# A change to a kernel

A Trainium2 kernel in raw Bass. Each change is traced through the code before it is run; then its result is given, and at the end why.

## The inputs

From the reference program:

~~~python
kernel_name = 'mk_conv_preact_d2_conv_nhwc64_r2_83c83b'
~~~

The reference program's inputs, by name, type and shape:

~~~text
x: float32 [32, 64, 32, 32]
L0_conv_qkv_w: float32 [64, 192]
L0_conv_qkv_b: float32 [192]
L0_conv_proj_w: float32 [64, 64]
L0_conv_proj_b: float32 [64]
L0_conv_meta_w1: float32 [2, 128]
L0_conv_meta_b1: float32 [128]
L0_conv_meta_w2: float32 [128, 4]
L0_conv_meta_b2: float32 [4]
L0_conv_tau: float32 [4]
L0_conv_ln1_g: float32 [64]
L0_conv_ln1_b: float32 [64]
L0_conv_ln2_g: float32 [64]
L0_conv_ln2_b: float32 [64]
L0_conv_ffn_w1: float32 [64, 256]
L0_conv_ffn_b1: float32 [256]
L0_conv_ffn_w2: float32 [256, 64]
L0_conv_ffn_b2: float32 [64]
L1_conv_conv_w: float32 [16, 64]
L1_conv_W1: float32 [448, 448]
L1_conv_b1: float32 [448]
L1_conv_W2: float32 [448, 448]
L1_conv_b2: float32 [448]
L1_conv_out_w: float32 [64, 7]
~~~

## The kernel

This version passes the check below. Parts that the changes do not touch are left out, as marked.

~~~python
from contextlib import ExitStack
import numpy as np
import concourse.bass as bass
from concourse import mybir
F32 = mybir.dt.float32
U32 = mybir.dt.uint32
ALU = mybir.AluOpType
ACT = mybir.ActivationFunctionType
X = mybir.AxisListType.X
B, C, H, W = 32, 64, 32, 32
PAIRS = B // 2
PIX = H * W
WS, SHIFT, HEADS = 8, 4, 4
DH = C // HEADS
TOK = WS * WS
UNITS = 2 * PAIRS
COLS = 512
# ... lines 18 to 20 left out
META = 128
SPAN = 2 * WS - 1
NORM_FLOOR = 1e-18
HALVES = ((0, 64), (64, 128))
# ... lines 25 to 27 left out
TOP = 6
OC = C // 10 + 1
INDIM = TOP * C + TOK
MT = INDIM // 4
OUTDIM = TOK * OC
def after(eng, sem, count, limit=None):
    if isinstance(count, int):
        if limit is not None:
            count = min(count, limit)
        if count <= 0:
            return
    eng.wait_ge(sem, count)
def there(index, limit):
    return not isinstance(index, int) or 0 <= index < limit
def build(nc, x, qkv_w, proj_w, meta_w1, meta_b1, meta_w2, meta_b2, ffn_w1, ffn_b1, ffn_w2,
          conv_w, mlp_w1, mlp_b1, mlp_w2, mlp_b2, out_w, c_vecs, c_consts, c_rel, c_mask, c_iota,
          rec_dram, bias_dram, out):
    with ExitStack() as whole:
        def sb(stack, name, shape, dt=F32):
            return stack.enter_context(nc.sbuf_tensor(name, shape, dt))
        def ps(stack, name, shape):
            return stack.enter_context(nc.psum_tensor(name, shape, F32))
        def sem(stack, name):
            return stack.enter_context(nc.semaphore(name))
# ... lines 52 to 55 left out
        ident, sum_image, spread_all, spread_even, spread_odd, spread_image = (
# ... lines 57 to 67 left out
        def gather_pieces(j):
            for wi in range(2):
                r = 16 * j + WS * wi + SHIFT
                rows = [(r, 0, WS)] if r + WS <= H else [(r, 0, H - r), (0, H - r, WS)]
# ... lines 72 to 79 left out
        def group_norm(stage, raw, dst, arrived, rstd_ps):
# ... lines 81 to 88 left out
            def sum_rows(eng, bank, src):
                for e in range(2):
                    for g in range(4):
                        at = 128 * (2 * g + e)
# ... lines 93 to 180 left out
        with ExitStack() as stage:
# ... lines 182 to 205 left out
            hid = sb(stage, "hid", [META, SPAN * SPAN])
# ... lines 207 to 209 left out
            hid_ps = ps(stage, "hid_ps", [128, COLS])
# ... lines 211 to 230 left out
            def bias_scalar(act):
# ... lines 232 to 237 left out
                for qx in range(WS):
                    first = WS - 1 - qx
                    last = act.activation(by_dy[:, :, qx], by_dist[:, :, first:first + WS], ACT.Copy)
                last.then_inc(by_dy_ready, 1)
            def bias_spread(act):
                act.wait_ge(by_dy_ready, 1)
                for qy in range(WS):
                    first = WS - 1 - qy
# ... lines 246 to 275 left out
            with nc.Block() as block:
# ... lines 277 to 285 left out
                def _(act):
                    act.preload_act_table_set(EXP_LN)
                    for dst, src in meta_loads:
                        act.dma_start(dst, src).then_inc(meta_in, 16)
# ... lines 290 to 294 left out
                def _(pool):
                    pool.memset(wv[:, :], 0.0).then_inc(zeroed, 1)
                    pool.wait_ge(zeroed, 1)
                    for dst, src in loads:
                        pool.dma_start(dst, src).then_inc(w_in, 16)
# ... lines 300 to 303 left out
                def _(dve):
                    links = [0]
                    def link(ins):
                        links[0] += 1
                        ins.then_inc(chain, 1)
                        dve.wait_ge(chain, links[0])
# ... lines 310 to 339 left out
        with ExitStack() as stage:
            s = {k: sem(stage, k) for k in (
# ... lines 342 to 362 left out
            forward_zero = sem(stage, "forward_zero")
            def rows(n):
# ... lines 365 to 380 left out
            def values(pe, p):
                if there(p, PAIRS):
                    pe.wait_ge(s["k_out"], 2 * p + 2)
                    for j in range(2):
                        for n in range(4):
                            cols = slice(128 * n, 128 * (n + 1))
# ... lines 387 to 415 left out
            def score(pe, p, q):
                if there(p, PAIRS):
# ... lines 418 to 421 left out
                    for i, m, w in WINDOWS:
                        at = slice(TOK * (4 * i + 2 * m + w), TOK * (4 * i + 2 * m + w + 1))
# ... lines 424 to 427 left out
                    last.then_inc(s["scores"], 1)
# ... lines 429 to 436 left out
            def mix(pe, p, a):
                if there(p, PAIRS):
                    pe.wait_ge(s["exped"], 8 * p + 4 * a + 4)
                    if a == 0:
                        if there(p + 1, PAIRS):
                            pe.wait_ge(s["queries"], 2 * (p + 1) + 2)
                        else:
                            pe.wait_ge(s["normed"], 2 * (p - 2) + 2)
                    else:
                        pe.wait_ge(s["heads"], 2 * p + 1)
                        if there(p + 2, PAIRS):
                            pe.wait_ge(s["q_out"], 2 * (p + 2) + 2)
                    for i, m, w in WINDOWS:
                        at = 4 * i + 2 * m + w
                        for j in range(2):
                            for hp in range(2):
                                pe.matmul(b_ps[0][rows(2 * j + hp), TOK * at:TOK * (at + 1)], vd[p % 2][:, WIN * j + at, a, hp],
                                          pt[a][2 * hp + j][:, 2 * i + m, TOK * w:TOK * (w + 1)], start=True, stop=True)
                    for j in range(2):
                        for hp in range(2):
                            last = pe.matmul(b_ps[1][rows(2 * j + hp), :], ones, pt[a][2 * hp + j][:, :, :],
                                             start=True, stop=True)
                    last.then_inc(s["mixed"], 1)
# ... lines 460 to 492 left out
            def copy_keys(act, p, a):
                if there(p, PAIRS):
                    act.wait_ge(s["k_ps"], p + 1)
                    after(act, s["keys_odd"], 2 * (p - 1) + a + 1)
                    act.activation(k_sb[a][:, :], a_ps[a][:, :], ACT.Identity, bias=bk).then_inc(s["k_out"], 1)
            def copy_queries(act, p, a):
                if there(p, PAIRS):
                    act.wait_ge(s["q_ps"], p + 1)
                    after(act, s["queries"], 2 * (p - 1) + a + 1)
                    act.activation(q_sb[a][:, :], b_ps[a][:, :], ACT.Identity, bias=bq).then_inc(s["q_out"], 1)
            def norm_log(act, p):
                if there(p, PAIRS):
                    act.wait_ge(s["norm_ps"], p + 1)
                    after(act, s["second_spread"], p)
                    act.activation(rn[:, :], n_ps[:, :], ACT.Ln, bias=eps[:, 1:2]).then_inc(s["norm_ln"], 1)
# ... lines 508 to 521 left out
            def exponent(act, p, b):
                if there(p, PAIRS):
# ... lines 524 to 526 left out
                    act.activation(pt[a][2 * hp + j][:, :, :], t_ps[:, :, :], ACT.Exp).then_inc(s["exped"], 1)
            def sum_recip(act, p, a):
                if there(p, PAIRS):
                    act.wait_ge(s["mixed"], 2 * p + a + 1)
# ... lines 531 to 534 left out
            def copy_projected(act, p, j):
                if there(p, PAIRS):
                    act.wait_ge(s["proj_ps"], p + 1)
                    after(act, s["unrolled"], 2 * (p - 1) + j + 1)
                    act.activation(cc[j][:, :], a_ps[j][:, :], ACT.Identity, bias=bp[:, 0:1]).then_inc(s["proj_out"], 1)
            def by_rows(act, p, j):
                if there(p, PAIRS):
                    act.wait_ge(s["skipped"], 2 * p + j + 1)
                    for i in range(2):
                        half = slice(TOK * 4 * i, TOK * 4 * (i + 1))
# ... lines 545 to 547 left out
            def var_log(act, p):
                if there(p, PAIRS):
                    act.wait_ge(s["var_ps"], p + 1)
                    after(act, s["rstd_ps"], p)
                    act.activation(rv[:, :], n_ps[0:C, :], ACT.Ln, bias=eps[0:C, 0:1]).then_inc(s["var_ln"], 1)
# ... lines 553 to 556 left out
            def bias_max(dve, p, b):
                if there(p, PAIRS):
                    n, hp, j = 8 * p + b, b // 2 % 2, b % 2
                    dve.wait_ge(s["scores"], n // 2 + 1)
# ... lines 561 to 564 left out
                    dve.tensor_reduce(mx[n % KEPT][:, :], sc[n % KEPT][:, :, :, :].rearrange("c m h k -> c (m h) k"),
                                      X, ALU.max).then_inc(s["row_max"], 1)
# ... lines 567 to 572 left out
            def scale_queries(dve, p, a):
                if there(p, PAIRS):
                    dve.wait_ge(s["first_spread"], p + 1)
                    after(dve, s["scores"], 4 * (p - 2) + 2 * a + 2)
                    dve.tensor_tensor(qu[p % 2][a][:, :], b_ps[a][:, :], q_sb[a][:, :], ALU.mult).then_inc(s["queries"], 1)
            def divide(dve, p, a):
                if there(p, PAIRS):
                    dve.wait_ge(s["sum_recip"], 2 * p + a + 1)
                    after(dve, s["proj_ps"], p - 1)
                    dve.tensor_tensor(ob[p % 2][a][:, :], b_ps[0][:, :], rsum[:, :], ALU.mult).then_inc(s["heads"], 1)
# ... lines 583 to 587 left out
            def square(pool, p, a, src, dst, arrived, done):
                if there(p, PAIRS):
                    pool.wait_ge(s[arrived], 2 * p + a + 1)
                    after(pool, s["norm_ps"], p)
                    pool.tensor_tensor(dst[a][:, :], src[a][:, :], src[a][:, :], ALU.mult).then_inc(s[done], 1)
            def square_projected(pool, p, j):
                if there(p, PAIRS):
                    pool.wait_ge(s["proj_out"], 2 * p + j + 1)
                    after(pool, s["var_ps"], p)
                    pool.tensor_tensor(csq[j][:, :], cc[j][:, :], cc[j][:, :], ALU.mult).then_inc(s["csq"], 1)
# ... lines 598 to 604 left out
            def skip(pool, p, j):
                if there(p, PAIRS):
                    pool.wait_ge(s["normed"], 2 * p + j + 1)
                    pool.tensor_tensor(cc[j][:, :], xu[:, 2 * p + j], cc[j][:, :], ALU.add).then_inc(s["skipped"], 1)
# ... lines 609 to 694 left out
            with nc.Block() as block:
# ... lines 696 to 709 left out
                def _(sp):
                    sp.wait_ge(forward_zero, 1)
                    for dst, src in forward_loads:
                        sp.dma_start(dst, src).then_inc(forward_in, 16)
# ... lines 714 to 719 left out
        SIDE = C + 2
        TURN = 2 * SIDE
        x1 = sb(whole, "x1", [128, PAIRS, PIX])
        iota = sb(whole, "iota", [128, TOK])
        iota_in = sem(whole, "iota_in")
        yt = flat[:, 0:PAIRS * 8 * TURN].rearrange("c (p g a n) -> c p g a n", p=PAIRS, g=8, a=2)
        with ExitStack() as stage:
            s = {k: sem(stage, "f_" + k) for k in (
# ... lines 728 to 738 left out
            x_back = [sem(stage, f"x_back{k}") for k in range(2)]
# ... lines 740 to 758 left out
            def rows(n):
                return slice(32 * n, 32 * (n + 1))
            def hidden(pe, i, k, half):
                u = 4 * i + k
                if there(u, UNITS):
# ... lines 764 to 766 left out
                    last.then_inc(s["hid_ps"], 1)
# ... lines 768 to 793 left out
            def sum_rows(pe, src):
                for e in range(2):
                    for g in range(4):
                        at = 128 * (2 * g + e)
                        last = pe.matmul(n_ps[rows(g), 0:128], group_rows, src[:, at:at + 128], start=(e == 0), stop=(e == 1))
                return last
            def pair_sum(pe, b, k):
                p = 2 * b + k
                if there(p, PAIRS):
# ... lines 803 to 811 left out
                    sum_rows(pe, x1[:, p]).then_inc(s["sum_ps"], 1)
# ... lines 813 to 817 left out
            def pair_square_sum(pe, b, k):
                p = 2 * b + k
                if there(p, PAIRS):
# ... lines 821 to 827 left out
                    for e in range(2):
                        for g in range(4):
                            at = 128 * (2 * g + e)
# ... lines 831 to 833 left out
            def gelu(act, i, k):
                u = 4 * i + k
                if there(u, UNITS):
                    after(act, s["out_ps"], u - 1)
                    for m in range(4):
                        if m % 2 == 0:
                            act.wait_ge(s["hid_ps"], 2 * u + m // 2 + 1)
                        act.activation(hs[:, u % 2, m], h_ps[m], ACT.Gelu, bias=fb1s[:, m // 2:m // 2 + 1])\
                           .then_inc(s["gelu"], 1)
            def copy_output(act, i, k):
                u = 4 * i + k
                if there(u, UNITS):
                    act.wait_ge(s["out_ps"], u + 1)
                    after(act, s["placed"], u - 7)
                    act.activation(cc[:, u % 8], c_ps[:, :], ACT.Identity, bias=fb2[:, 0:1]).then_inc(s["out"], 1)
            def rstds(act, b):
                if there(b, SETS):
# ... lines 851 to 853 left out
                    act.activation(rv[:, :], n_ps[:, :], ACT.Ln, bias=eps[:, 0:1]).then_inc(s["ln"], 1)
# ... lines 855 to 879 left out
            def place(dve, b, k):
                u = 4 * b + k
                if there(u, UNITS):
# ... lines 883 to 887 left out
                    for r0, c0, t0, t1, w0, w1 in unroll_pieces(j):
                        dst, src = (t.rearrange("c (h w) -> c h w", w=W)[:, r0:r0 + t1 - t0, c0:c0 + w1 - w0]
# ... lines 890 to 917 left out
            BATCHES = ((0, EARLY), (EARLY, PAIRS))
# ... lines 919 to 933 left out
            def turn_var(pe, b):
                first, last_pair = BATCHES[b]
# ... lines 936 to 944 left out
            def spread_pixels(pe, b):
                first, last_pair = BATCHES[b]
# ... lines 947 to 951 left out
            def turn_job(pe, j):
                p, half = j // 2, j % 2
# ... lines 954 to 967 left out
            def turn_rstds(act, b):
                first, last_pair = BATCHES[b]
                at = slice(2 * first, 2 * last_pair)
                act.wait_ge(s["turn_var"], b + 1)
                act.activation(turn_rstd[:, at], c_ps[0:W, at], ACT.Ln, bias=eps[0:W, 0:1]).then_inc(s["turn_rstd"], 1)
                act.wait_ge(s["turn_rstd"], 2 * b + 1)
                act.activation(turn_rstd[:, at], turn_rstd[:, at], ACT.Exp, scale=-0.5).then_inc(s["turn_rstd"], 1)
# ... lines 975 to 1094 left out
            with nc.Block() as block:
                @block.sync
                def _(sp):
                    for lo, hi in HALVES:
                        sp.dma_start(cw_in[lo:hi, :], conv_w).then_inc(s["w_in"], 16)
                    sp.dma_start(iota[:, :], c_iota).then_inc(iota_in, 16)
                    for p in range(PAIRS):
                        after(sp, s["placed"], 2 * p - 2)
                        for a, (lo, hi) in enumerate(HALVES):
                            sp.dma_start(xr[lo:hi, p % 2], x_pairs[a, :, p]).then_inc(x_back[p % 2], 16)
                @block.gpsimd
                def _(pool):
# ... lines 1107 to 1109 left out
                    for a, (lo, hi) in enumerate(HALVES):
                        first = SIDE * a
# ... lines 1112 to 1114 left out
                    for a, (lo, hi) in enumerate(HALVES):
                        first = SIDE * a + C
# ... lines 1117 to 1120 left out
                    for e in range(2):
                        last = pool.tensor_copy(
                            to_pixels[:, e].rearrange("w (b h x) -> w b h x", b=2, h=WS),
                            ident[0:W, 16 * e:16 * (e + 1)].rearrange("w (b x) -> w b x", b=2).unsqueeze(2)
                            .broadcast_to([W, 2, WS, WS]))
                    last.then_inc(s["zero"], 1)
                    for p in range(PAIRS):
                        pool.wait_ge(s["centred"], p + 1)
                        after(pool, s["sq_ps"], p - 1)
                        pool.tensor_tensor(square[:, p % 2], xs[:, p], xs[:, p], ALU.mult).then_inc(s["square"], 1)
                @block.vector
                def _(dve):
                    links = [0]
                    def link(ins):
                        links[0] += 1
                        ins.then_inc(s["chain"], 1)
                        dve.wait_ge(s["chain"], links[0])
                    dve.wait_ge(forward_in, 16 * len(forward_loads))
                    link(dve.tensor_reduce(fsum[:, :, 0], fw2_in[:, :, :], X, ALU.add))
                    link(dve.tensor_scalar(fsum[:, :, 1], fsum[:, :, 0], -1.0 / C, None, ALU.mult))
                    link(dve.tensor_tensor(fw2[:, :, :], fw2_in[:, :, :],
                                           fsum[:, :, 1].unsqueeze(2).broadcast_to([128, 2, C]), ALU.add))
                    dve.wait_ge(s["b2_mean"], 1)
                    link(dve.tensor_tensor(fb2[:, :], ffn_bias, c_ps[:, 0:1], ALU.subtract))
                    link(dve.tensor_tensor(fb1s[:, :], fb1[:, :], c_ps[:, 1:3], ALU.add))
                    link(dve.tensor_tensor(b12[:, :], b1, b2, ALU.add))
                    assert links[0] == FORWARD_LINKS
# ... lines 1148 to 1156 left out
                        last = pe.matmul(c_ps[:, m + 1:m + 2], fw1[:, 0, m], b1, start=True, stop=True)
                    last.then_inc(s["b2_mean"], 1)
                    for n in STEPS:
                        tensor_step(pe, n)
                    tensor_drain(pe)
                @block.scalar
                def _(act):
                    act.wait_ge(forward_in, 16 * len(forward_loads))
                    act.wait_ge(s["chain"], FORWARD_LINKS)
                    for n in range(SETS + 1):
                        scalar_step(act, n)
                    turn_rstds(act, 0)
                    for j in range(2 * EARLY):
                        take_turned(act, j)
                    turn_rstds(act, 1)
                    for j in range(2 * EARLY + 1, JOBS, 2):
                        take_turned(act, j)
        scores = sb(whole, "scores_sb", [128, PAIRS, 8, 2])
        tail_in = sem(whole, "tail_in")
        tail_zero = sem(whole, "tail_zero")
        w1 = sb(whole, "w1", [128, TOP // 2, INDIM])
        w1s = sb(whole, "w1s", [128, INDIM])
        w2 = sb(whole, "w2", [MT, 4, OUTDIM])
        mb = sb(whole, "mb", [MT, 4])
        mb2r = sb(whole, "mb2r", [128, OUTDIM])
        ow = sb(whole, "ow", [128, 128])
        PICKS = 32
        r = sb(whole, "r", [128, 2, 64, PICKS])
        st_t = sb(whole, "st_t", [128, 2, 256])
        tail_loads = [(w1[:, :, :], mlp_w1[0:TOP * C].rearrange("(s k) n -> k s n", k=2 * C)),
                      (w2[:, :, :], mlp_w2.rearrange("(m k) n -> k m n", k=MT)), (mb[:, :], mlp_b1),
                      (mb2r[:, :], mlp_b2.rearrange("(a n) -> a n", a=1).broadcast_to([128, OUTDIM]))]
        for a, (lo, hi) in enumerate(HALVES):
            tail_loads += [(w1s[lo:hi, :], mlp_w1[TOP * C:INDIM])]
# ... lines 1191 to 1201 stand in the diff
            top = sb(stage, "top", [128, 4, 8])
            tidx = sb(stage, "tidx", [128, 4, 8], U32)
            tidf = sb(stage, "tidf", [128, 4, 8])
            zeros = sb(stage, "zeros", [128, TOK])
            sel = sb(stage, "sel", [128, TOP, 4, TOK])
            picked = [sb(stage, f"picked{k}", [128, 4, 128]) for k in range(2)]
            feat = sb(stage, "feat", [128, TOP // 2, 2, 256])
            hid = sb(stage, "mlp_hid", [MT, 4, COLS])
            rec = r[:, :, :, :].rearrange("c t n x -> c (t n x)")[:, 0:4 * OUTDIM].rearrange("c (t n) -> c t n", t=4)
# ... lines 1211 to 1222 stand in the diff
                src = src.rearrange("c m (b s q a) -> c m b s q a", b=2, q=2, a=2)
                for q, (q_lo, q_hi) in enumerate(HALVES):
# ... lines 1225 to 1250 stand in the diff
                        for a, (lo, hi) in enumerate(HALVES):
                            sp.dma_start(out_pairs[a, :, p], x1[lo:hi, p]).then_inc(s["stored"], 16)
                    for p in range(PAIRS):
                        store(p)
                    sp.wait_ge(s["stored"], 32 * PAIRS)
                @block.gpsimd
                def _(pool):
                    pool.memset(ow[:, :], 0.0).then_inc(tail_zero, 1)
                    pool.memset(st_t[:, :, :], 0.0)
                    for t in range(2):
                        last = pool.memset(r[:, t], 0.0)
                    last.then_inc(tail_zero, 1)
                @block.vector
                def _(dve):
                    links = [0]
                    def link(ins):
# ... lines 1267 to 1383 stand in the diff
                            p, gp, j = 2 * n + m // 8, m % 8, m % 4
                            last = pe.matmul(psb[4 + n % 2][PICKS * j:PICKS * (j + 1), 128 * (m // 4):128 * (m // 4 + 1)],
                                             r[:, p // 8, 8 * (p % 8) + gp], yt[:, p, gp, :, 0:C], start=True, stop=True)
# ... lines 1387 to 1434 stand in the diff
    ident = np.eye(128, dtype=np.float32)
    image = (rows[:, None] // C == rows[None, :] // C).astype(np.float32)
    half, head, copy = rows // DH % 2, rows // 4 % HEADS, rows % 4
    same = (half[:, None] == rows[None, :] // C) & (head[:, None] == rows[None, :] % C // DH) & (copy[:, None] == 0)
    spreads = [same, same & (head[:, None] % 2 == 0), same & (head[:, None] % 2 == 1),
               (half[:, None] == rows[None, :] // C) & (rows[:, None] % DH == 0)]
    spreads = [a.astype(np.float32) for a in spreads]
    part = rows[0:2 * DH]
    sum_heads = ((rows[:, None] // C == part[None, :] // DH)
                 & (rows[:, None] % C // DH == part[None, :] // 4 % HEADS)).astype(np.float32)
    at = np.arange(1 - WS, WS)
    rel = -np.stack(np.meshgrid(at, at, indexing="ij"), 0).reshape(2, -1).astype(np.float32)
    rel = (np.sign(rel) * np.log1p(np.abs(rel))).astype(np.float32)
    mask = np.zeros((128, 2, 2, TOK), np.float32)
    for low in range(2):
        for m in range(2):
            for w in range(2):
                ty, tx = np.arange(TOK) // WS, np.arange(TOK) % WS
                region = 2 * (low & (ty >= WS - SHIFT)) + ((m & w) & (tx >= WS - SHIFT))
                differ = region[:, None] != region[None, :]
                mask[TOK * w:TOK * (w + 1), low, m] = np.where(differ, -100.0, 0.0)
    iota = np.tile(np.arange(TOK, dtype=np.float32), (128, 1))
    return {"c_consts": np.concatenate([ident, image, *spreads, sum_heads], axis=1), "c_rel": rel, "c_mask": mask,
            "c_iota": iota}
_L0 = ["qkv_w", "proj_w", "meta_w1", "meta_b1", "meta_w2", "meta_b2", "ffn_w1", "ffn_b1", "ffn_w2"]
_VECTORS = ["qkv_b", "proj_b", "ln1_g", "ln1_b", "ln2_g", "ln2_b", "ffn_b2", "tau"]
_L1 = ["conv_w", "W1", "b1", "W2", "b2", "out_w"]
_INS = ["x"] + [f"L0_conv_{n}" for n in _L0] + [f"L1_conv_{n}" for n in _L1]
def kernel(**inputs):
    import concourse.bacc as _bacc
    from concourse.bass_utils import run_bass_kernel_spmd as _run
    nc = _bacc.Bacc("TRN2", target_bir_lowering=False, num_devices=1)
    arrays, args = {}, []
# ... lines 1468 to 1471 left out
    vectors = np.concatenate([a.reshape(-1, C) for a in vectors.values()]).T
    vectors = np.ascontiguousarray(np.concatenate([np.tile(vectors, (2, 1)), tau_rows[:, None]], axis=1))
    given["L1_conv_b1"] = given["L1_conv_b1"].reshape(4, MT).T
# ... lines 1475 to 1480 left out
    args.append(nc.dram_tensor("rec_scratch", (512, OUTDIM), F32, kind="Internal").ap())
    args.append(nc.dram_tensor("bias_scratch", (HEADS, TOK * TOK), F32, kind="Internal").ap())
    args.append(nc.dram_tensor("out_0_dram", (B, C, H, W), F32, kind="ExternalOutput").ap())
# ... lines 1484 to 1486 left out
~~~

## The check

Each version is built for the chip and then run in the instruction-level simulator with its race detector on. The run must end, and the outputs must be finite and agree with the reference within bounds. A version can fail by a data race, a semaphore race, a deadlock, NaN or inf, wrong values, a read of memory that it has not written, or a refusal by the build. The simulator fills memory that was never written with NaN and refuses most reads of bytes that still belong to an earlier tile. The race detector takes semaphore waits and drains, with what follows from them, as order. Queue order serves between TensorE's matmuls and transposes, except in the row-tile case below; on another engine it does not order a compute instruction's write after an earlier compute instruction's read, whatever the distance. It also counts as data races, when nothing orders them, two engines on one PSUM bank and 32-partition quadrant, reads included; two matmuls from different row tiles of one tiling mode into one bank and quadrant; and two Pool instructions in which different Q7 cores both read or both write the same 16 partitions, the cores being counted from each operand's start partition. A wait on an engine's compute instruction covers its earlier compute instructions. Most reads of SBUF or PSUM bytes last written under another tensor's name are refused, padding included.

## Change 1, to the kernel above

~~~diff
--- before.py
+++ after.py
@@ -1191,11 +1191,11 @@
             tail_loads += [(ow[32 * q + OC * a:32 * q + OC * (a + 1), lo:hi], out_w) for q in range(4)]
         with ExitStack() as stage:
             s = {k: sem(stage, "t_" + k) for k in (
-                "own", "rows", "exped", "pick", "picked_t", "picked_a", "picked_b", "st_t", "st_copied", "gathered",
-                "gathered_copied", "feat_ps", "feat_a", "feat_b", "hid_ps", "hid", "rec_ps", "rec", "mixed",
+                "own", "rows", "exped", "pick", "picked_t", "picked_a", "picked_b", "st_copied", "gathered",
+                "gathered_copied", "feat_ps", "feat_a", "feat_b", "feat_c", "hid_ps", "hid", "rec_ps", "rec", "mixed",
                 "added", "stored")}
             rec_out = [sem(stage, f"rec_out{h}") for h in range(2)]
-            rec_in = [sem(stage, f"rec_in{h}") for h in range(2)]
+            rec_in = [sem(stage, f"rec_in{k}") for k in range(4)]
             e = sb(stage, "e", [128, 4, TOK])
             pr, st, cm = (sb(stage, n, [128, 4, TOK]) for n in ("pr", "st", "cm"))
             esum = sb(stage, "esum", [128, 4])
@@ -1211,12 +1211,17 @@
             grid = xs[:, 0:4]
             psb = [ps(stage, f"bank{k}", [128, COLS]) for k in range(8)]
             ROW_TILES = (0, 2, 1, 3)
-            def spread_picks(copy, n, t, half, b):
+            def spread_picks(copy, n, b):
                 lo, hi = HALVES[b]
+                t, half = n // 2, n % 2
                 return copy(
                     r[lo:hi, t, :, 2 * (TOP * b + 3 * half):2 * (TOP * b + 3 * half + 3)]
                     .rearrange("c p (s a) -> c s p a", a=2),
                     psb[n % 2][lo:hi, 0:384].rearrange("c (s p a) -> c s p a", s=3, a=2))
+            def spread_st(copy, h, b):
+                lo, hi = HALVES[b]
+                return copy(st_t[lo:hi].rearrange("c a (n b) -> c a n b", b=2)[:, :, 64 * h:64 * (h + 1), b],
+                            psb[1][lo:hi, 384:512].rearrange("c (n a) -> c a n", a=2))
             def spread_feat(copy, n, a):
                 lo, hi = HALVES[a]
                 src = psb[6 + n % 2][lo:hi, :].rearrange("c (m x) -> c m x", x=PICKS)[:, :, 0:4 * TOP]
@@ -1225,26 +1230,30 @@
                     last = copy(feat[q_lo:q_hi, :, a, 32 * n:32 * (n + 1)].rearrange("c s (m b) -> c m b s", b=2),
                                 src[:, :, :, :, q, a])
                 return last
-            def spread_rec(eng, h, a):
-                eng.wait_ge(rec_out[h], 32)
-                rows = rec_dram[256 * a + 128 * h:256 * a + 128 * (h + 1)]
-                for q in range(4):
-                    first = 32 * q + OC * a
-                    src = rows.rearrange("(k q g) (o l) -> q o k g l", k=2, q=4, l=TOK)[q]
-                    dst = grid[first:first + OC, 2 * h:2 * h + 2].rearrange("o k (g l) -> o k g l", l=TOK)
-                    for k in range(2):
-                        eng.dma_start(dst[:, k], src[:, k]).then_inc(rec_in[h], 16)
+            MIX_BANKS = ((4, 5, 6, 7), (0, 1, 2, 3))
+            MIX_SETS = (0, 0, 1, 0, 1, 0, 1, 0)
+            def mix_bank(u, q):
+                return psb[MIX_BANKS[MIX_SETS[u]][q]]
             with nc.Block() as block:
                 @block.sync
                 def _(sp):
                     sp.wait_ge(tail_zero, 1)
                     for dst, src in tail_loads:
                         sp.dma_start(dst, src).then_inc(tail_in, 16)
-                    for i, t in enumerate(ROW_TILES):
-                        sp.wait_ge(s["rec"], i + 1)
-                        sp.dma_start(rec_dram[128 * t:128 * (t + 1), :], rec[:, t]).then_inc(rec_out[i // 2], 16)
-                        if i % 2 == 1:
-                            spread_rec(sp, i // 2, 0)
+                    for h in range(2):
+                        for i in range(2):
+                            t = ROW_TILES[2 * h + i]
+                            sp.wait_ge(s["rec"], 2 * h + i + 1)
+                            sp.dma_start(rec_dram[128 * t:128 * (t + 1), :], rec[:, t]).then_inc(rec_out[h], 16)
+                        sp.wait_ge(rec_out[h], 32)
+                        for k in range(2):
+                            for a in range(2):
+                                rows = rec_dram[256 * a + 128 * h:256 * a + 128 * (h + 1)]
+                                for q in range(4):
+                                    first = 32 * q + OC * a
+                                    src = rows.rearrange("(k q g) (o l) -> q o k g l", k=2, q=4, l=TOK)[q]
+                                    dst = grid[first:first + OC, 2 * h:2 * h + 2].rearrange("o k (g l) -> o k g l", l=TOK)
+                                    sp.dma_start(dst[:, k], src[:, k]).then_inc(rec_in[2 * h + k], 16)
                     out_pairs = out.rearrange("(a p) c h w -> a c p (h w)", a=2)
                     def store(p):
                         sp.wait_ge(s["added"], 8 * (p // 4) + p % 4 + 5)
@@ -1267,117 +1276,152 @@
                         links[0] += 1
                         ins.then_inc(s["pick"], 1)
                         dve.wait_ge(s["pick"], links[0])
-                    for b, (lo, hi) in enumerate(HALVES):
-                        last = dve.tensor_copy(scores[lo:hi], yt[lo:hi, :, :, :, C + b])
-                    last.then_inc(s["own"], 1)
+                    def own(h):
+                        for b, (lo, hi) in enumerate(HALVES):
+                            last = dve.tensor_copy(scores[lo:hi, 8 * h:8 * (h + 1)], yt[lo:hi, 8 * h:8 * (h + 1), :, :, C + b])
+                        last.then_inc(s["own"], 1)
+                    full = [128, 2, TOK]
+                    def choose(h):
+                        tiles = range(2 * h, 2 * h + 2)
+                        at = slice(2 * h, 2 * h + 2)
+                        dve.wait_ge(s["exped"], h + 1)
+                        link(dve.tensor_reduce(esum[:, at], e[:, at, :], X, ALU.add))
+                        link(dve.reciprocal(esum[:, at], esum[:, at]))
+                        link(dve.tensor_tensor(pr[:, at, :], e[:, at, :], esum[:, at].unsqueeze(2).broadcast_to(full), ALU.mult))
+                        for t in tiles:
+                            last = dve.max(top[:, t], pr[:, t])
+                        link(last)
+                        for t in tiles:
+                            last = dve.max_index(tidx[:, t], top[:, t], pr[:, t])
+                        link(last)
+                        link(dve.tensor_copy(tidf[:, at, :], tidx[:, at, :]))
+                    def weigh(h):
+                        tiles = range(2 * h, 2 * h + 2)
+                        at = slice(2 * h, 2 * h + 2)
+                        for k in range(TOP):
+                            last = dve.tensor_tensor(sel[:, k, at], iota[:, :].unsqueeze(1).broadcast_to(full),
+                                                     tidf[:, at, k:k + 1].broadcast_to(full), ALU.is_equal)
+                        link(last)
+                        link(dve.tensor_reduce(st[:, at, :].rearrange("c t l -> c (t l)"),
+                                               sel[:, :, at, :].rearrange("c k t l -> c (t l) k"), X, ALU.add))
+                        for t in tiles:
+                            last = dve.tensor_tensor_scan(cm[:, t], st[:, t], zeros[:, :], 0.0, ALU.add, ALU.add)
+                        link(last)
+                        link(dve.tensor_tensor(cm[:, at, :], cm[:, at, :], st[:, at, :], ALU.mult))
+                        link(dve.tensor_tensor(st[:, at, :], st[:, at, :], pr[:, at, :], ALU.subtract))
+                        link(dve.tensor_tensor(st[:, at, :], st[:, at, :], pr[:, at, :], ALU.add))
+                        for k in range(TOP):
+                            last = dve.scalar_tensor_tensor(sel[:, k, at].rearrange("c t l -> c (t l)"),
+                                                            cm[:, at, :].rearrange("c t l -> c (t l)"), float(k + 1),
+                                                            st[:, at, :].rearrange("c t l -> c (t l)"),
+                                                            ALU.is_equal, ALU.mult)
+                        link(last)
+                    def take_picks(h):
+                        dve.wait_ge(tail_zero, 2)
+                        for n in range(2 * h, 2 * h + 2):
+                            dve.wait_ge(s["picked_t"], n + 1)
+                            spread_picks(dve.tensor_copy, n, 0).then_inc(s["picked_a"], 1)
+                        spread_st(dve.tensor_copy, h, 0).then_inc(s["st_copied"], 1)
+                    def take_feat(n):
+                        dve.wait_ge(s["feat_ps"], n + 1)
+                        spread_feat(dve.tensor_copy, n, 0).then_inc(s["feat_c"], 1)
+                    def take_rec(h):
+                        dve.wait_ge(tail_in, 16 * len(tail_loads))
+                        for i in range(2):
+                            dve.wait_ge(s["rec_ps"], 2 * h + i + 1)
+                            dve.tensor_tensor(rec[:, ROW_TILES[2 * h + i]], psb[i][:, 0:OUTDIM], mb2r[:, :], ALU.add)\
+                               .then_inc(s["rec"], 1)
+                    def add(u):
+                        k, half = u // 2, u % 2
+                        dve.wait_ge(s["mixed"], u + 1)
+                        for q in range(4):
+                            v = x1[:, 4 * k + q, COLS * half:COLS * (half + 1)]
+                            dve.tensor_tensor(v, v, mix_bank(u, q)[:, :], ALU.add).then_inc(s["added"], 1)
+                    own(0)
+                    own(1)
                     dve.memset(zeros[:, :], 0.0)
                     dve.wait_ge(iota_in, 16)
-                    dve.wait_ge(s["exped"], 2)
-                    full = [128, 4, TOK]
-                    link(dve.tensor_reduce(esum[:, :], e[:, :, :], X, ALU.add))
-                    link(dve.reciprocal(esum[:, :], esum[:, :]))
-                    link(dve.tensor_tensor(pr[:, :, :], e[:, :, :], esum[:, :].unsqueeze(2).broadcast_to(full), ALU.mult))
-                    for t in range(4):
-                        last = dve.max(top[:, t], pr[:, t])
-                    link(last)
-                    for t in range(4):
-                        last = dve.max_index(tidx[:, t], top[:, t], pr[:, t])
-                    link(last)
-                    link(dve.tensor_copy(tidf[:, :, :], tidx[:, :, :]))
-                    for k in range(TOP):
-                        last = dve.tensor_tensor(sel[:, k], iota[:, :].unsqueeze(1).broadcast_to(full),
-                                                 tidf[:, :, k:k + 1].broadcast_to(full), ALU.is_equal)
-                    link(last)
-                    link(dve.tensor_reduce(st[:, :, :].rearrange("c t l -> c (t l)"),
-                                           sel[:, :, :, :].rearrange("c k t l -> c (t l) k"), X, ALU.add))
-                    for t in range(4):
-                        last = dve.tensor_tensor_scan(cm[:, t], st[:, t], zeros[:, :], 0.0, ALU.add, ALU.add)
-                    link(last)
-                    link(dve.tensor_tensor(cm[:, :, :], cm[:, :, :], st[:, :, :], ALU.mult))
-                    link(dve.tensor_tensor(st[:, :, :], st[:, :, :], pr[:, :, :], ALU.subtract))
-                    link(dve.tensor_tensor(st[:, :, :], st[:, :, :], pr[:, :, :], ALU.add))
-                    for k in range(TOP):
-                        last = dve.scalar_tensor_tensor(sel[:, k].rearrange("c t l -> c (t l)"),
-                                                        cm[:, :, :].rearrange("c t l -> c (t l)"), float(k + 1),
-                                                        st[:, :, :].rearrange("c t l -> c (t l)"),
-                                                        ALU.is_equal, ALU.mult)
-                    link(last)
+                    choose(0)
+                    weigh(0)
                     assert links[0] == N_PICK
-                    dve.wait_ge(tail_zero, 2)
-                    for n in range(4):
-                        dve.wait_ge(s["picked_t"], n + 1)
-                        spread_picks(dve.tensor_copy, n, n // 2, n % 2, 0).then_inc(s["picked_a"], 1)
-                    dve.wait_ge(s["st_t"], 1)
-                    for b, (lo, hi) in enumerate(HALVES):
-                        last = dve.tensor_copy(st_t[lo:hi].rearrange("c a (n b) -> c a n b", b=2)[:, :, :, b],
-                                               psb[2][lo:hi, 0:256].rearrange("c (n a) -> c a n", a=2))
-                    last.then_inc(s["st_copied"], 1)
-                    for n in range(8):
-                        dve.wait_ge(s["feat_ps"], n + 1)
-                        spread_feat(dve.tensor_copy, n, 0).then_inc(s["feat_a"], 1)
-                    dve.wait_ge(tail_in, 16 * len(tail_loads))
-                    for i, t in enumerate(ROW_TILES):
-                        dve.wait_ge(s["rec_ps"], i + 1)
-                        dve.tensor_tensor(rec[:, t], psb[4 + i][:, 0:OUTDIM], mb2r[:, :], ALU.add).then_inc(s["rec"], 1)
-                    for k in range(4):
-                        for half in range(2):
-                            dve.wait_ge(s["mixed"], 2 * k + half + 1)
-                            for q in range(4):
-                                v = x1[:, 4 * k + q, COLS * half:COLS * (half + 1)]
-                                dve.tensor_tensor(v, v, psb[2 * q + half][:, :], ALU.add).then_inc(s["added"], 1)
+                    choose(1)
+                    take_picks(0)
+                    weigh(1)
+                    assert links[0] == 2 * N_PICK
+                    take_picks(1)
+                    take_feat(4)
+                    take_rec(0)
+                    for n in range(5, 8):
+                        take_feat(n)
+                    add(0)
+                    take_rec(1)
+                    for u in range(1, 8):
+                        add(u)
                 @block.scalar
                 def _(act):
                     def copy(dst, src):
                         return act.activation(dst, src, ACT.Copy)
+                    def take_picks(h):
+                        act.wait_ge(tail_zero, 2)
+                        for n in range(2 * h, 2 * h + 2):
+                            act.wait_ge(s["picked_t"], n + 1)
+                            spread_picks(copy, n, 1).then_inc(s["picked_b"], 1)
+                        spread_st(copy, h, 1).then_inc(s["st_copied"], 1)
+                    def take_gathered(n):
+                        act.wait_ge(s["gathered"], n + 1)
+                        after(act, s["feat_ps"], n - 1)
+                        copy(picked[n % 2][:, :, :], psb[4 + n % 2][:, :].rearrange("c (m k) -> c m k", m=4))\
+                            .then_inc(s["gathered_copied"], 1)
+                    def take_feat(n):
+                        act.wait_ge(s["feat_ps"], n + 1)
+                        if n < 4:
+                            spread_feat(copy, n, 0).then_inc(s["feat_a"], 1)
+                        spread_feat(copy, n, 1).then_inc(s["feat_b"], 1)
+                    def activate(h):
+                        for m in range(4):
+                            act.wait_ge(s["hid_ps"], 4 * h + m + 1)
+                            act.activation(hid[:, m].rearrange("c (a h n) -> c a h n", a=2, h=2)[:, :, h],
+                                           psb[2 + m % 2][0:MT, 0:256].rearrange("c (a n) -> c a n", a=2),
+                                           ACT.Relu, bias=mb[:, m:m + 1]).then_inc(s["hid"], 1)
                     act.preload_act_table_set(EXP_LN)
                     for t in range(2):
                         act.wait_ge(s["rows"], t + 1)
                         act.activation(e[:, 2 * t:2 * t + 2], psb[t][:, 0:128].rearrange("c (b l) -> c b l", b=2),
                                        ACT.Exp).then_inc(s["exped"], 1)
-                    act.wait_ge(tail_zero, 2)
-                    for n in range(4):
-                        act.wait_ge(s["picked_t"], n + 1)
-                        spread_picks(copy, n, n // 2, n % 2, 1).then_inc(s["picked_b"], 1)
-                    def spread(n):
-                        act.wait_ge(s["feat_ps"], n + 1)
-                        spread_feat(copy, n, 1).then_inc(s["feat_b"], 1)
-                    for n in range(8):
-                        act.wait_ge(s["gathered"], n + 1)
-                        after(act, s["feat_ps"], n - 1)
-                        copy(picked[n % 2][:, :, :], psb[4 + n % 2][:, :].rearrange("c (m k) -> c m k", m=4))\
-                            .then_inc(s["gathered_copied"], 1)
-                        if n >= 1:
-                            spread(n - 1)
-                    spread(7)
+                    take_picks(0)
+                    take_gathered(0)
+                    for n in range(1, 4):
+                        take_gathered(n)
+                        take_feat(n - 1)
+                    take_feat(3)
+                    take_picks(1)
                     act.wait_ge(tail_in, 16 * len(tail_loads))
-                    for m in range(4):
-                        act.wait_ge(s["hid_ps"], m + 1)
-                        act.activation(hid[:, m], psb[m][0:MT, :], ACT.Relu, bias=mb[:, m:m + 1]).then_inc(s["hid"], 1)
-                    for h in range(2):
-                        spread_rec(act, h, 1)
+                    activate(0)
+                    take_gathered(4)
+                    for n in range(5, 8):
+                        take_gathered(n)
+                        take_feat(n - 1)
+                    take_feat(7)
+                    activate(1)
                 @block.tensor
                 def _(pe):
-                    pe.wait_ge(s["own"], 1)
-                    for t in range(2):
-                        pe.transpose(psb[t][:, 0:128], scores[:, 8 * t:8 * t + 8].rearrange("c p g a -> c (p g a)"),
-                                     ident).then_inc(s["rows"], 1)
-                    pe.wait_ge(s["pick"], N_PICK)
-                    pe.wait_ge(s["exped"], 2)
-                    for n in range(4):
-                        t, half = n // 2, n % 2
-                        after(pe, s["picked_a"], n - 1)
-                        after(pe, s["picked_b"], n - 1)
-                        for k in range(3):
-                            last = pe.transpose(psb[n % 2][:, 128 * k:128 * (k + 1)],
-                                                sel[:, 3 * half + k, 2 * t:2 * t + 2].rearrange("c b l -> c (b l)"),
-                                                ident)
-                        last.then_inc(s["picked_t"], 1)
-                    for t in range(2):
-                        last = pe.transpose(psb[2][:, 128 * t:128 * (t + 1)],
-                                            st[:, 2 * t:2 * t + 2].rearrange("c b l -> c (b l)"), ident)
-                    last.then_inc(s["st_t"], 1)
-                    pe.wait_ge(s["picked_a"], 4)
-                    pe.wait_ge(s["picked_b"], 4)
+                    def turn_picks(h):
+                        pe.wait_ge(s["pick"], N_PICK * (h + 1))
+                        pe.wait_ge(s["exped"], 2)
+                        for n in range(2 * h, 2 * h + 2):
+                            if h == 1:
+                                pe.wait_ge(s["picked_a"], n - 1)
+                                pe.wait_ge(s["picked_b"], n - 1)
+                                pe.wait_ge(s["st_copied"], 2)
+                            half = n % 2
+                            for k in range(3):
+                                last = pe.transpose(psb[n % 2][:, 128 * k:128 * (k + 1)],
+                                                    sel[:, 3 * half + k, 2 * h:2 * h + 2].rearrange("c b l -> c (b l)"),
+                                                    ident)
+                            if half == 1:
+                                last = pe.transpose(psb[1][:, 384:512],
+                                                    st[:, 2 * h:2 * h + 2].rearrange("c b l -> c (b l)"), ident)
+                            last.then_inc(s["picked_t"], 1)
                     def gather(n):
                         after(pe, s["gathered_copied"], n - 1)
                         for m in range(16):
@@ -1387,48 +1431,90 @@
                         last.then_inc(s["gathered"], 1)
                     def turn_back(n):
                         pe.wait_ge(s["gathered_copied"], n + 1)
-                        after(pe, s["feat_a"], n - 1)
                         after(pe, s["feat_b"], n - 1)
+                        if n < 6:
+                            after(pe, s["feat_a"], n - 1)
+                        else:
+                            pe.wait_ge(s["feat_c"], n - 5)
                         for m in range(4):
                             last = pe.transpose(psb[6 + n % 2][:, 128 * m:128 * (m + 1)], picked[n % 2][:, m], ident)
                         last.then_inc(s["feat_ps"], 1)
-                    gather(0)
-                    for n in range(1, 8):
-                        gather(n)
-                        turn_back(n - 1)
-                    turn_back(7)
-                    pe.wait_ge(s["feat_a"], 8)
-                    pe.wait_ge(s["feat_b"], 8)
-                    pe.wait_ge(s["st_copied"], 1)
-                    pe.wait_ge(tail_in, 16 * len(tail_loads))
-                    for m in range(4):
-                        cols = slice(MT * m, MT * (m + 1))
-                        for k in range(TOP // 2):
-                            pe.matmul(psb[m][0:MT, :], w1[:, k, cols], feat[:, k].rearrange("c a n -> c (a n)"),
-                                      start=(k == 0), stop=False)
-                        pe.matmul(psb[m][0:MT, :], w1s[:, cols], st_t[:, :, :].rearrange("c a n -> c (a n)"),
-                                  start=False, stop=True).then_inc(s["hid_ps"], 1)
-                    pe.wait_ge(s["hid"], 4)
-                    for i, t in enumerate(ROW_TILES):
+                    def first_layer(h):
+                        pe.wait_ge(s["feat_b"], 4 * (h + 1))
+                        pe.wait_ge(s[("feat_a", "feat_c")[h]], 4)
+                        pe.wait_ge(s["st_copied"], 2 * (h + 1))
+                        pe.wait_ge(tail_in, 16 * len(tail_loads))
                         for m in range(4):
-                            last = pe.matmul(psb[4 + i][:, 0:OUTDIM], hid[:, m, 128 * t:128 * (t + 1)], w2[:, m],
-                                             start=(m == 0), stop=(m == 3))
-                        last.then_inc(s["rec_ps"], 1)
-                    def mix(k, half):
-                        after(pe, s["added"], 8 * (k - 1) + 4 * (half + 1))
+                            cols = slice(MT * m, MT * (m + 1))
+                            after(pe, s["hid"], 4 * h + m - 1)
+                            bank = psb[2 + m % 2][0:MT, 0:256]
+                            for k in range(TOP // 2):
+                                pe.matmul(bank, w1[:, k, cols], feat[:, k, :, 128 * h:128 * (h + 1)],
+                                          start=(k == 0), stop=False)
+                            pe.matmul(bank, w1s[:, cols], st_t[:, :, 128 * h:128 * (h + 1)],
+                                      start=False, stop=True).then_inc(s["hid_ps"], 1)
+                    def second_layer(h):
+                        pe.wait_ge(s["hid"], 4 * (h + 1))
+                        pe.wait_ge(s["picked_a"], 4)
+                        pe.wait_ge(s["picked_b"], 4)
+                        pe.wait_ge(s["st_copied"], 4)
+                        after(pe, s["rec"], 2 * h)
+                        for i in range(2):
+                            t = ROW_TILES[2 * h + i]
+                            for m in range(4):
+                                last = pe.matmul(psb[i][:, 0:OUTDIM], hid[:, m, 128 * t:128 * (t + 1)], w2[:, m],
+                                                 start=(m == 0), stop=(m == 3))
+                            last.then_inc(s["rec_ps"], 1)
+                    def mix(u):
+                        k, half = u // 2, u % 2
+                        pe.wait_ge(rec_in[k], 128)
+                        before = [v for v in range(u) if MIX_SETS[v] == MIX_SETS[u]]
+                        if before:
+                            pe.wait_ge(s["added"], 4 * (before[-1] + 1))
+                        elif MIX_SETS[u] == 0:
+                            pe.wait_ge(s["gathered_copied"], 8)
+                            pe.wait_ge(s["feat_b"], 8)
+                            pe.wait_ge(s["feat_c"], 4)
+                        else:
+                            pe.wait_ge(s["rec"], len(ROW_TILES))
+                            pe.wait_ge(s["hid"], 8)
                         for y in range(2):
                             for q in range(4):
                                 rows = slice(32 * q, 32 * q + 2 * OC)
                                 blk = grid[rows, k].rearrange("o (y x h w) -> o y h x w", y=4, x=4, h=8)[:, 2 * half + y]
-                                last = pe.matmul(psb[2 * q + half][:, 256 * y:256 * (y + 1)], ow[rows, :], blk,
+                                last = pe.matmul(mix_bank(u, q)[:, 256 * y:256 * (y + 1)], ow[rows, :], blk,
                                                  start=True, stop=True)
                         last.then_inc(s["mixed"], 1)
-                    pe.wait_ge(s["rec"], len(ROW_TILES))
-                    for k in range(4):
-                        if k % 2 == 0:
-                            pe.wait_ge(rec_in[k // 2], 256)
-                        for half in range(2):
-                            mix(k, half)
+                    for t in range(2):
+                        pe.wait_ge(s["own"], t + 1)
+                        pe.transpose(psb[t][:, 0:128], scores[:, 8 * t:8 * t + 8].rearrange("c p g a -> c (p g a)"),
+                                     ident).then_inc(s["rows"], 1)
+                    turn_picks(0)
+                    pe.wait_ge(s["picked_a"], 2)
+                    pe.wait_ge(s["picked_b"], 2)
+                    gather(0)
+                    for n in range(1, 4):
+                        gather(n)
+                        turn_back(n - 1)
+                    turn_back(3)
+                    turn_picks(1)
+                    first_layer(0)
+                    pe.wait_ge(s["picked_a"], 4)
+                    pe.wait_ge(s["picked_b"], 4)
+                    gather(4)
+                    gather(5)
+                    turn_back(4)
+                    second_layer(0)
+                    gather(6)
+                    turn_back(5)
+                    gather(7)
+                    turn_back(6)
+                    turn_back(7)
+                    first_layer(1)
+                    mix(0)
+                    second_layer(1)
+                    for u in range(1, 8):
+                        mix(u)
 N_PICK = 13
 def shape_constants():
     rows = np.arange(128)
~~~

### Trace

1. Hunks in order.
- Semaphores: `st_t` dropped, `feat_c` added, `rec_in` grows from 2 to 4.
- `spread_picks` derives t, half from n; new `spread_st` reads `psb[1][lo:hi, 384:512]` into `st_t`.
- `spread_rec` removed; SP issues all `grid` loads; `mix_bank` with `MIX_SETS`.
- DVE: split by h into `own`, `choose`, `weigh`, `take_picks`, `take_feat` (n=4..7), `take_rec` (banks 0, 1), `add`.
- ACT: `take_picks`, `take_feat` (both a for n<4), `activate` on banks 2, 3; its DMAs removed.
- PE: `turn_picks`, `first_layer` (banks 2, 3), `second_layer` (banks 0, 1), `mix(u)`, new order.

2. Counts. `choose` has 6 links, `weigh` 7: 13 = `N_PICK`, then 26. `take_picks(0)` adds none. `picked_a` and `picked_b` reach 4, `feat_a` 4, `feat_c` 4, `feat_b` 8, `hid` 8, `rec` 4, `added` 32. Each `rec_in[2h+k]` gets 2×4 DMAs ×16 = 128, and `mix` waits for the full 128.

3. `st_copied` has two incrementers, DVE and ACT, with waits at 2 and 4. Can two increments of one engine meet 2? The h=1 increments follow `picked_t >= 4`, which PE raises only after `pe.wait_ge(s["st_copied"], 2)` in `turn_picks(1)`. So 2 is exactly DVE(0) plus ACT(0), and 4 is the total.

4. Banks 0, 1 in the pick phase. `turn_picks(0)` waits `exped >= 2`, so both Exp reads are over. n=1 writes bank 1 columns 0:512, then one increment. `spread_st` has no wait of its own but follows `picked_t >= 2h+2` on the same engine. DVE reads partitions 0:64, ACT 64:128: different quadrants. `turn_picks(1)`: n=2 waits `picked_a/b >= 1`, n=3 waits `>= 2`, both wait `st_copied >= 2`, covering the h=0 reads. `choose(1)` and `weigh(1)` touch only slice 2:4 of `sel`, `st`; PE's h=0 transposes read 0:2. The `zeros` memset is covered by the later links.

5. Values. Old `st_t` index n = 64t + local; new slice `64*h:64*(h+1)` gives flat columns 128h:128(h+1), what `first_layer(h)` reads. `spread_feat` writes columns 32n:32n+32, so n=4h..4h+3 fill the same range. `activate(h)` writes `hid` columns 256a+128h..+128, that is t = 2a+h; `ROW_TILES[2h+i]` gives 0, 2 for h=0 and 1, 3 for h=1. They match. `gather(n)` uses p = 2n, 2n+1, so `r[:, 0]` for n<4 (after `picked_a/b >= 2`) and `r[:, 1]` for n≥4 (after `>= 4`). The moving operands are [128, 2, 128] with a strided middle dim, 256 columns in one bank.

6. Banks 6, 7. For n<4 only ACT reads. The printed destination halves `q` loop, while `src` uses `HALVES[a]`, so DVE (a=0) and ACT (a=1) stay in different quadrants for n≥4. `turn_back(n)` overwrites after the readers of n−2: n=2..5 wait `feat_a`, `feat_b >= n-1` (max 4); n=6 waits `feat_c >= 1` (n=4), n=7 `feat_c >= 2` (n=5). Covered.

7. Banks 2, 3. `first_layer(h)` m waits `hid >= 4h+m-1`: h=0, m=2 needs 1 (the read of m=0, bank 2); h=1, m=0 needs 3 (global read 2, bank 2), m=1 needs 4. ACT reads one bank while PE writes the other. Each group starts with `start=(k == 0)`.

8. `second_layer(0)` writes banks 0, 1 after `picked_a/b >= 4` and `st_copied >= 4`; `second_layer(1)` after `rec >= 2`. `rec` aliases `r`: flat 4096 elements per partition, `r[:, 0]` is 0:2048. OC=7, OUTDIM=448, `rec` spans 0:1792, all inside `r[:, 0]`. `take_rec(0)` follows `rec_ps`, issued on PE after `gather(0..3)`; the Trainium skill ("PSUM — Partial Sum Buffer") has matmuls complete in program order. `gather(6)`, `gather(7)` read only `r[:, 1]`. No overlap.

9. Mix banks. Sets by u: 0,0,1,0,1,0,1,0. u=0 waits for all readers of banks 4–7 (`gathered_copied 8`, `feat_b 8`, `feat_c 4`). u=1 waits `added >= 4`. u=2 (banks 0–3) waits `rec >= 4`, `hid >= 8`. u=3: before = [0,1], waits 8; u=4: [2], waits 12; u=7: last is 5, waits 24. Each row tile q (partitions 32q..32q+14) has its own bank within a mix. Across tiling modes, earlier writes to these banks are ordered through the reader waits just listed. `store(p)` waits 8k + q + 5, the add of u=2k+1 at q; the order of `added` is unchanged.

10. Deadlock? PE: `turn_picks(1)` needs pick 26; DVE passes `take_picks(0)` (needs `picked_t 2`, `tail_zero 2`) and `weigh(1)`. ACT gathers 0–3 and feats 0–3 follow PE in step, then `take_picks(1)` needs `picked_t 4`, issued before `first_layer(0)`, whose m=2 needs `activate(0)`: reachable. `gather(4)`, `gather(5)` need `gathered_copied` 3, 4. `turn_back(4)` needs 5: ACT after `activate(0)`, with `feat_ps >= 3`. `second_layer(0)` passes. `gather(6)` needs 5; ACT `take_gathered(5)` needs `feat_ps 4`; `turn_back(5)` needs 6. `gather(7)` needs 6. `turn_back(6)` needs `feat_c 1`, `feat_b 5`, copied 7. DVE: `take_feat(4)`, `take_rec(0)` (`rec_ps 2` already issued), feats 5–7. `first_layer(1)` needs `feat_c 4`, `feat_b 8`; m=2 needs `activate(1)`. `mix(0)` needs `rec_in[0]`, from SP after `rec 2`. `add(0)`, then `take_rec(1)` after `second_layer(1)`. `mix(1)` needs `added 4`; `mix(2)` `rec_in[1]`, `rec 4`. SP reaches the stores after h=1. No cycle.

11. `grid = xs[:, 0:4]`. The loads write `xs` slots 0..3, and `yt` is a view of `flat`. Does `xs` share bytes with `flat`? The definition of `xs` is left out. It matters because the order changed: before, the loads came after all eight gathers; now h=0 loads (slots 0, 1) are ordered only after `rec >= 2`, hence after `gather(0..5)` (pairs 0–11), while `gather(6)`, `gather(7)` still read `yt` pairs 12–15. Test on the printed sizes: TURN = 132, a pair takes 8×132 = 1056 elements, so pairs 12–15 lie at 12672:16896. `xs[:, p]` is 1024 wide (`mix` splits it 4×4×8×8). Slots 0, 1 cover 2048 elements; they would reach 12672 only at an offset above 10624, and `yt` itself was written from turned data in the prior stage. With 16 slots of 1024 the view needs 16384 elements, so such an offset would need a `flat` beyond 27008 elements; nothing printed indicates that. `own(h)` reads of `yt` precede everything. The h=1 loads follow `rec >= 4`, after all gathers.

12. DRAM. For each h, reads of rows 256a+128h follow `rec_out[h] >= 32`, the two tiles t = h, 2+h. Full counts only.

13. No fault was traced to a failure. The riskiest new access is the early `grid` load beside `gather(6)`/`gather(7)`; it is ordered after `gather(5)` by `sp.wait_ge(s["rec"], 2 * h + i + 1)` and touches only slots 0, 1. Next is `st_copied`, closed by the wait at 2 in `turn_picks(1)`. The version is expected to pass.

Verdict before the run: it passes the check (chance of passing: 82 in 100).

### Result

The version passed the check. It also gave the right result on a Trainium2 chip.

## Why change 1 passed

A near version failed with a data race:

~~~text
PsumBankConflict: PSUM bank conflict (core 0): DVE READ(bank1) and the earlier Activation READ(bank1) both use PSUM bank 1, partitions 64-95, and nothing orders them: the earlier instruction is Activation instruction #924 and engine DVE is only synchronized with Activation instructions through #922.
Prior Instruction I-10763 : ACT Activation wait:S[t_picked_t]>=2 out=[dt.float32@r_set+262162:[[4096, 64], [2, 3], [32, 64], [1, 2]]] in=[dt.float32@bank1_set+32768:[[512, 64], [1, 384]], 0, 1, 0] func=ActivationFunctionType.Copy  update:S[t_picked_b]++1
[cut]
~~~

From that version to this one:

~~~diff
--- before.py
+++ after.py
@@ -1219,4 +1219,8 @@
                     .rearrange("c p (s a) -> c s p a", a=2),
                     psb[n % 2][lo:hi, 0:384].rearrange("c (s p a) -> c s p a", s=3, a=2))
+            def spread_st(copy, h, b):
+                lo, hi = HALVES[b]
+                return copy(st_t[lo:hi].rearrange("c a (n b) -> c a n b", b=2)[:, :, 64 * h:64 * (h + 1), b],
+                            psb[1][lo:hi, 384:512].rearrange("c (n a) -> c a n", a=2))
             def spread_feat(copy, n, a):
                 lo, hi = HALVES[a]
@@ -1318,9 +1322,5 @@
                             dve.wait_ge(s["picked_t"], n + 1)
                             spread_picks(dve.tensor_copy, n, 0).then_inc(s["picked_a"], 1)
-                        for b, (lo, hi) in enumerate(HALVES):
-                            last = dve.tensor_copy(
-                                st_t[lo:hi].rearrange("c a (n b) -> c a n b", b=2)[:, :, 64 * h:64 * (h + 1), b],
-                                psb[1][lo:hi, 384:512].rearrange("c (n a) -> c a n", a=2))
-                        last.then_inc(s["st_copied"], 1)
+                        spread_st(dve.tensor_copy, h, 0).then_inc(s["st_copied"], 1)
                     def take_feat(n):
                         dve.wait_ge(s["feat_ps"], n + 1)
@@ -1367,4 +1367,5 @@
                             act.wait_ge(s["picked_t"], n + 1)
                             spread_picks(copy, n, 1).then_inc(s["picked_b"], 1)
+                        spread_st(copy, h, 1).then_inc(s["st_copied"], 1)
                     def take_gathered(n):
                         act.wait_ge(s["gathered"], n + 1)
@@ -1412,5 +1413,5 @@
                                 pe.wait_ge(s["picked_a"], n - 1)
                                 pe.wait_ge(s["picked_b"], n - 1)
-                                pe.wait_ge(s["st_copied"], 1)
+                                pe.wait_ge(s["st_copied"], 2)
                             half = n % 2
                             for k in range(3):
@@ -1442,5 +1443,5 @@
                         pe.wait_ge(s["feat_b"], 4 * (h + 1))
                         pe.wait_ge(s[("feat_a", "feat_c")[h]], 4)
-                        pe.wait_ge(s["st_copied"], h + 1)
+                        pe.wait_ge(s["st_copied"], 2 * (h + 1))
                         pe.wait_ge(tail_in, 16 * len(tail_loads))
                         for m in range(4):
@@ -1457,5 +1458,5 @@
                         pe.wait_ge(s["picked_a"], 4)
                         pe.wait_ge(s["picked_b"], 4)
-                        pe.wait_ge(s["st_copied"], 2)
+                        pe.wait_ge(s["st_copied"], 4)
                         after(pe, s["rec"], 2 * h)
                         for i in range(2):
~~~

The tightest place is PSUM bank 1 in the pick phase. The change moves the `st` transpose into `psb[1][:, 384:512]`, beside the pick columns 0:384. After `picked_t >= 2` both DVE and ACT read that bank, and nothing orders one engine after the other.

The deciding rule is in the check and in the Trainium skill ("PSUM — Partial Sum Buffer"): two engines on one bank and 32-partition quadrant collide, reads included, even on disjoint columns; different quadrants are clean.

`spread_st(dve.tensor_copy, h, 0)` keeps DVE on partitions 0:64 and `spread_st(copy, h, 1)` keeps ACT on 64:128, the split `spread_picks` uses.

The near version looped `for b, (lo, hi) in enumerate(HALVES)` on DVE. The message names ACT's I-10763, which waits for `picked_t >= 2`, reads bank 1 from partition 64 over 384 columns and raises `picked_b`: `spread_picks(copy, n, 1)` at n=1. The DVE read on partitions 64-95 is that loop's b=1 copy of `psb[1][64:128, 384:512]`, the only DVE read there that no wait puts after ACT's. Message and skill page agree.

With two incrementers `st_copied` totals 4, so PE's waits become 2, `2 * (h + 1)` and 4. The wait at 2 stands before the h=1 transposes, so only the two h=0 increments can meet it.

The trace in hindsight. Step 4 decided it: DVE on partitions 0:64 and ACT on 64:128 is the split the near version lacked for the `st` columns of bank 1. Step 3 closed the recounted `st_copied` waits.

Step 11 rested on the left-out definition of `xs` and a size argument about `flat`; the pass shows the detector found no race between the early `grid` loads and `gather(6)`, `gather(7)`. Step 13 ranked the `grid` load riskiest and left out the bank 1 reads, where the near version broke.

To carry over. When a change puts a new result into spare columns of a PSUM bank that VectorE and ScalarE already read by partition halves, check that each new read stays in its engine's quadrants or waits on the other engine, and recount the waits on a semaphore that gains a second incrementer.
